# A change to a kernel

A Trainium2 kernel in Tile for eight cores. Each change is traced through the code before it is run; then its result is given, and at the end why.

## The inputs

From the reference program:

~~~python
kernel_name = 'mk_seq_postln_d1_jaxref_r4_1978d0'
~~~

The reference program's inputs, by name, type and shape, before any split over the cores:

~~~text
L0_attn_x: bfloat16 [4, 1024, 256]
L0_attn_Wq: bfloat16 [256, 256]
L0_attn_Wk: bfloat16 [256, 256]
L0_attn_Wv: bfloat16 [256, 256]
L0_attn_Wfc: bfloat16 [256, 256]
L0_ffn_router_weight: bfloat16 [32, 256]
L0_ffn_router_bias: bfloat16 [32]
L0_ffn_gate_w: bfloat16 [32, 128, 256]
L0_ffn_up_w: bfloat16 [32, 128, 256]
L0_ffn_down_w: bfloat16 [32, 256, 128]
L0_ffn_shared_gate_w: bfloat16 [256, 256]
L0_ffn_shared_up_w: bfloat16 [256, 256]
L0_ffn_shared_down_w: bfloat16 [256, 256]
~~~

## The kernel

This version passes the check below. Lines that stand in the diff are not repeated here, as marked.

~~~python
import concourse.bass as bass
from concourse import mybir
from concourse.masks import make_identity
BF = mybir.dt.bfloat16
F32 = mybir.dt.float32
F16 = mybir.dt.float16
I32 = mybir.dt.int32
AF = mybir.ActivationFunctionType
OP = mybir.AluOpType
# ... lines 10 to 29 stand in the diff
        else:
            nc.scalar.activation(out[:, j, :], h(j), AF.Identity, bias=nm[:, j:j + 1], scale=rs[:, j:j + 1])
def kernel(tc, ins, outs):
    nc = tc.nc
    out = outs[0]
    V, A, G, PE = nc.vector, nc.scalar, nc.gpsimd, nc.tensor
    x = ins["L0_attn_x"][:, :, :].rearrange("a b c -> (a b) c")
    gw = ins["L0_ffn_gate_w"][:, :, :].rearrange("e i h -> (e i) h")
    uw = ins["L0_ffn_up_w"][:, :, :].rearrange("e i h -> (e i) h")
    dw = ins["L0_ffn_down_w"][:, :, :].rearrange("e h i -> (e h) i")
    with tc.sbuf_pool(name="sb", bufs=1) as sb, tc.sbuf_pool(name="sm", bufs=1) as sm, \
            tc.tile_pool(name="dr", bufs=1, space=bass.MemoryType.DRAM) as dr, tc.sbuf_pool(name="wk", bufs=3) as wk:
        abp = tc.sbuf_pool(name="ab", bufs=1)
        ab = abp.__enter__()
        xp_ = ab.tile([128, 4, 256], BF, name="xp_")
        wq = ab.tile([128, 2, 256], BF, name="wq")
        wkk = ab.tile([128, 2, 256], BF, name="wkk")
        wv = ab.tile([128, 2, 256], BF, name="wv")
        rb1 = sm.tile([128, 32], BF, name="rb1")
        A.dma_start(out=xp_[:], in_=x.rearrange("(j p) c -> p j c", p=128))
        nc.sync.dma_start(out=wq[:], in_=ins["L0_attn_Wq"][:, :].rearrange("(b p) c -> p b c", p=128))
        A.dma_start(out=wkk[:], in_=ins["L0_attn_Wk"][:, :].rearrange("(b p) c -> p b c", p=128))
        nc.sync.dma_start(out=wv[:], in_=ins["L0_attn_Wv"][:, :].rearrange("(b p) c -> p b c", p=128))
        A.dma_start(out=rb1[:], in_=ins["L0_ffn_router_bias"][:].unsqueeze(0).to_broadcast([128, 32]))
        xT = sb.tile([128, 2, 512], BF, name="xT")
        WqkT = ab.tile([128, 2, 512], BF, name="WqkT")
        WvP = ab.tile([128, 2, 16, 2, 16], BF, name="WvP")
        WfT = ab.tile([128, 2, 256], BF, name="WfT")
        WrT = sb.tile([128, 2, 32], BF, name="WrT")
        sgT = sb.tile([128, 2, 256], BF, name="sgT")
        suT = sb.tile([128, 2, 256], BF, name="suT")
        sdT = sb.tile([128, 2, 256], BF, name="sdT")
        GT = sb.tile([128, 2, 4096], BF, name="GT")
        UT = sb.tile([128, 2, 4096], BF, name="UT")
        DT = sb.tile([128, 8192], BF, name="DT")
        tr = nc.sync.dma_start_transpose
        tr(out=WfT[:], in_=ins["L0_attn_Wfc"][:, :])
        tr(out=WrT[:], in_=ins["L0_ffn_router_weight"][:, :])
        tr(out=sgT[:], in_=ins["L0_ffn_shared_gate_w"][:, :])
        tr(out=suT[:], in_=ins["L0_ffn_shared_up_w"][:, :])
        tr(out=sdT[:], in_=ins["L0_ffn_shared_down_w"][:, :])
        for ck in range(8):
            r5 = slice(512 * ck, 512 * ck + 512)
            r10 = slice(1024 * ck, 1024 * ck + 1024)
            tr(out=GT[:, :, r5], in_=gw[r5, :])
            tr(out=UT[:, :, r5], in_=uw[r5, :])
            tr(out=DT[:, r10].unsqueeze(1), in_=dw[r10, :])
        idb = sb.tile([128, 128], BF, name="idb")
        make_identity(nc, idb[:])
        pi = sm.tile([128, 1], I32, name="pi")
        G.iota(pi[:], pattern=[[0, 1]], base=0, channel_multiplier=1)
        WfP = ab.tile([128, 2, 16, 256], BF, name="WfP")
        G.memset(WfP[:].rearrange("p a b c -> p (a b c)").bitcast(F32), 0.0)
        wz = ab.tile([128, 512], BF, name="wz")
        V.memset(wz[:], 0.0)
        mag = sm.tile([128, 4], F32, name="mag")
        V.memset(mag[:], -0.5)
        dum = sm.tile([128, 4], F32, name="dum")
        A.activation(dum[:], mag[:], AF.Exp)
        idh = sb.tile([128, 128], F16, name="idh")
        V.tensor_copy(idh[:], idb[:])
        pb = sm.tile([128, 2], I32, name="pb")
        V.tensor_single_scalar(out=pb[:, 0:1], in_=pi[:], scalar=1, op=OP.bitwise_and)
        V.tensor_single_scalar(out=pb[:, 1:2], in_=pi[:], scalar=16, op=OP.bitwise_and)
        mo = sm.tile([128, 2], F32, name="mo")
        ms = sm.tile([128, 2], F32, name="ms")
        V.tensor_copy(mo[:, 1:2], pb[:, 0:1])
        V.tensor_scalar(out=ms[:, 1:2], in0=pb[:, 1:2], scalar1=0.0625, scalar2=None, op0=OP.mult)
        V.tensor_scalar(out=mo[:, 0:1], in0=mo[:, 1:2], scalar1=-1.0, scalar2=1.0, op0=OP.mult, op1=OP.add)
        V.tensor_scalar(out=ms[:, 0:1], in0=ms[:, 1:2], scalar1=-1.0, scalar2=1.0, op0=OP.mult, op1=OP.add)
        wfd = dr.tile([256, 256], BF, name="wfd")
        G.dma_start(out=wfd[:, :].rearrange("(k p) o -> p k o", p=128), in_=WfT[:])
        for j in range(4):
            for s2 in range(2):
                G.dma_start(out=WfP[32 * j + 16 * s2:32 * j + 16 * s2 + 16, s2],
                            in_=wfd[:, :].rearrange("(h d) o -> d h o", d=16))
        ng = sm.tile([128, 32], I32, name="ng")
        G.iota(ng[:], pattern=[[1, 32]], base=0, channel_multiplier=0)
        nidx = sm.tile([128, 32], F32, name="nidx")
        G.tensor_scalar(out=nidx[:], in0=ng[:], scalar1=-1e-30, scalar2=None, op0=OP.mult)
        io32 = sm.tile([32, 32], F32, name="io32")
        G.tensor_copy(io32[:], ng[0:32, :])
        ecol = sm.tile([32, 1], F16, name="ecol")
        G.tensor_copy(ecol[:], pi[0:32, :])
        tri = sm.tile([32, 32], F16, name="tri")
# ... lines 115 to 124 stand in the diff
            def bank(shape, dt, name, b):
                return pa.tile(shape, dt, tag=name, name=name, offset=2048 * b)
# ... lines 127 to 160 stand in the diff
                        if T == 0 and o == 1:
# ... lines 162 to 410 stand in the diff
~~~

## The check

Each version is built for the chip and then run in the instruction-level simulator with its race detector on. The run must end, and the outputs must be finite and agree with the reference within bounds. A version can fail by a data race, a semaphore race, a deadlock, NaN or inf, wrong values, a read of memory that it has not written, or a refusal by the build. The simulator fills memory that was never written with NaN and refuses most reads of bytes that still belong to an earlier tile. Tile gives a tile its slot at its first write; tiles of one tag take their slots in the order in which the code first writes them, while other ready work may be reordered; a deadlock over slots is found when the kernel is built. The race detector takes semaphore waits and drains, with what follows from them, as order. Queue order serves between TensorE's matmuls and transposes, except in the row-tile case below; on another engine it does not order a compute instruction's write after an earlier compute instruction's read, whatever the distance. It also counts as data races, when nothing orders them, two engines on one PSUM bank and 32-partition quadrant, reads included; two matmuls from different row tiles of one tiling mode into one bank and quadrant; and two Pool instructions in which different Q7 cores both read or both write the same 16 partitions, the cores being counted from each operand's start partition. A wait on an engine's compute instruction covers its earlier compute instructions. Most reads of SBUF or PSUM bytes last written under another tensor's name are refused, padding included.

## Change 1, to the kernel above

~~~diff
--- before.py
+++ after.py
@@ -10,20 +10,20 @@
 AX = mybir.AxisListType
 def input_shard_spec():
     return {"L0_attn_x": (("core_a", "core_b"), "hbm", None)}
-def layernorm(nc, sm, h, out, mag, tag):
-    st = sm.tile([128, 4, 6], F32, name="st" + tag)
-    mv = sm.tile([128, 4, 2], F32, name="mv" + tag)
-    for j in range(4):
+def layernorm(nc, sm, h, out, mag, tag, nb=4):
+    st = sm.tile([128, nb, 6], F32, name="st" + tag)
+    mv = sm.tile([128, nb, 2], F32, name="mv" + tag)
+    for j in range(nb):
         nc.vector.bn_stats(out=st[:, j, :], in_=h(j))
-    for j in range(4):
+    for j in range(nb):
         nc.vector.bn_aggr(out=mv[:, j, :], in_=st[:, j, :])
-    ve = sm.tile([128, 4], F32, name="ve" + tag)
+    ve = sm.tile([128, nb], F32, name="ve" + tag)
     nc.vector.tensor_scalar(out=ve[:], in0=mv[:, :, 1], scalar1=1e-5, scalar2=None, op0=OP.add)
-    rs = sm.tile([128, 4], F32, name="rs" + tag)
-    nc.gpsimd.tensor_tensor(out=rs[:], in0=ve[:], in1=mag[:], op=OP.pow)
-    nm = sm.tile([128, 4], F32, name="nm" + tag)
+    rs = sm.tile([128, nb], F32, name="rs" + tag)
+    nc.gpsimd.tensor_tensor(out=rs[:], in0=ve[:], in1=mag[:, 0:nb], op=OP.pow)
+    nm = sm.tile([128, nb], F32, name="nm" + tag)
     nc.vector.scalar_tensor_tensor(out=nm[:], in0=mv[:, :, 0], scalar=-1.0, in1=rs[:], op0=OP.mult, op1=OP.mult)
-    for j in range(4):
+    for j in range(nb):
         if j % 2:
             nc.vector.tensor_scalar(out=out[:, j, :], in0=h(j), scalar1=mv[:, j, 0:1], scalar2=rs[:, j:j + 1],
                                     op0=OP.subtract, op1=OP.mult)
@@ -115,10 +115,18 @@
         G.memset(tri[:], 1.0)
         G.affine_select(out=tri[:], in_=tri[:], pattern=[[1, 32]], compare_op=OP.is_gt, fill=0.0, base=0,
                         channel_multiplier=-1)
+        m4 = sm.tile([32, 1], F32, name="m4")
+        G.tensor_scalar(out=m4[:], in0=pi[0:32, :], scalar1=3.5, scalar2=None, op0=OP.is_gt)
+        sel4 = sm.tile([32, 4, 128], F16, name="sel4")
+        G.memset(sel4[:].rearrange("p a b -> p (a b)"), 1.0)
+        G.affine_select(out=sel4[:], in_=sel4[:], pattern=[[-1, 4], [0, 128]], compare_op=OP.is_equal, fill=0.0, base=0,
+                        channel_multiplier=1)
         on1 = sm.tile([128, 1], F16, name="on1")
         G.memset(on1[:], 1.0)
         rb = sm.tile([128, 32], F32, name="rb")
-        G.tensor_copy(rb[:], rb1[:])
+        G.tensor_scalar(out=rb[:], in0=rb1[:], scalar1=0.5, scalar2=None, op0=OP.add)
+        gs = sm.tile([128, 4, 8], F32, name="gs")
+        G.memset(gs[:].rearrange("p j g -> p (j g)"), -1e30)
         x1h = sb.tile([128, 4, 256], F16, name="x1h")
         x1T = sb.tile([128, 2, 512], F16, name="x1T")
         with tc.psum_pool(name="pa", bufs=1) as pa:
@@ -127,34 +135,43 @@
             wm = bank([128, 512], F32, "wm", 3)
             for _ in range(6):
                 PE.matmul(wm[:], lhsT=wz[:, 0:128], rhs=wz[:], start=True, stop=True)
-            tp = [bank([128, 1024], BF, f"tp{i}", i) for i in range(3)]
-            for j in range(4):
-                for k in range(2):
-                    PE.transpose(tp[0][:, 512 * k + 128 * j:512 * k + 128 * j + 128], xp_[:, j, 128 * k:128 * k + 128],
-                                 idb[:])
-            V.tensor_copy(xT[:].rearrange("p k r -> p (k r)"), tp[0][:])
-            for w, o in ((wq, 0), (wkk, 256)):
+            ET = mybir.EngineType
+            with tc.manual_schedule(engines={ET.PE, ET.DVE, ET.Activation}):
+                tp = [bank([128, 1024], BF, f"tp{i}", i) for i in range(3)]
+                for j in range(4):
+                    for k in range(2):
+                        PE.transpose(tp[0][:, 512 * k + 128 * j:512 * k + 128 * j + 128],
+                                     xp_[:, j, 128 * k:128 * k + 128], idb[:])
+                for w, o in ((wq, 0), (wkk, 256)):
+                    for b in range(2):
+                        for k in range(2):
+                            PE.transpose(tp[1][:, 512 * k + o + 128 * b:512 * k + o + 128 * b + 128],
+                                         w[:, b, 128 * k:128 * k + 128], idb[:])
+                V.tensor_copy(xT[:].rearrange("p k r -> p (k r)"), tp[0][:])
+                A.copy(WqkT[:, 0], tp[1][:, 0:512])
+                V.tensor_copy(WqkT[:, 1], tp[1][:, 512:1024])
                 for b in range(2):
                     for k in range(2):
-                        PE.transpose(tp[1][:, 512 * k + o + 128 * b:512 * k + o + 128 * b + 128],
-                                     w[:, b, 128 * k:128 * k + 128], idb[:])
-            A.copy(WqkT[:, 0], tp[1][:, 0:512])
-            V.tensor_copy(WqkT[:, 1], tp[1][:, 512:1024])
-            for b in range(2):
-                for k in range(2):
-                    PE.transpose(tp[2][:, 256 * k + 128 * b:256 * k + 128 * b + 128], wv[:, b, 128 * k:128 * k + 128],
-                                 idb[:])
-            V.tensor_copy(WvP[:].rearrange("p k t o d -> p (k t) o d"),
-                          tp[2][:, 0:512].rearrange("p (t d) -> p t d", d=16).unsqueeze(2).to_broadcast([128, 32, 2, 16]))
-            xq = xT[:].rearrange("p k (q T) -> p k T q", T=4)
-            qk = [bank([128, 512], F32, f"qk{T}", 4 + T) for T in range(4)]
-            QKp = ab.tile([128, 4, 2, 16, 2, 16], F16, name="QKp")
-            QKT = ab.tile([128, 4, 2, 32, 16], F16, name="QKT")
-            K2 = ab.tile([128, 4, 16, 16], F16, name="K2")
-            with tc.manual_schedule(engines={mybir.EngineType.DVE}):
-                for T in range(4):
-                    for k in range(2):
-                        PE.matmul(qk[T][:], lhsT=xq[:, k, T], rhs=WqkT[:, k, :], start=(k == 0), stop=(k == 1))
+                        PE.transpose(tp[2][:, 256 * k + 128 * b:256 * k + 128 * b + 128],
+                                     wv[:, b, 128 * k:128 * k + 128], idb[:])
+                V.tensor_copy(WvP[:].rearrange("p k t o d -> p (k t) o d"),
+                              tp[2][:, 0:512].rearrange("p (t d) -> p t d", d=16).unsqueeze(2)
+                              .to_broadcast([128, 32, 2, 16]))
+                xq = xT[:].rearrange("p k (q T) -> p k T q", T=4)
+                qk = [bank([128, 512], F32, f"qk{T}", 4 + T) for T in range(4)]
+                QKp = ab.tile([128, 4, 2, 16, 2, 16], F16, name="QKp")
+                QKT = ab.tile([128, 4, 2, 32, 16], F16, name="QKT")
+                K2 = ab.tile([128, 4, 16, 16], F16, name="K2")
+                VT = ab.tile([128, 64, 2, 16], F16, name="VT")
+                V2 = ab.tile([128, 64, 32], F16, name="V2")
+                P = ab.tile([128, 2, 4, 8, 16], F16, name="P")
+                Pn = ab.tile([128, 2, 4, 8, 16], F16, name="Pn")
+                PT = ab.tile([128, 2, 4, 4, 32], F16, name="PT")
+                at = ab.tile([128, 16, 4, 4, 4], F16, name="at")
+                xc = xT[:].rearrange("p k (b c n) -> p k c b n", c=4, n=16)
+                S = [None, None]
+                rz = [None, None]
+                def evac(T):
                     for o in range(2):
                         dst = QKp[:, T, :, :, o, :].rearrange("p a h d -> p (a h) d")
                         src = qk[T][:].rearrange("p (n d) -> p n d", d=16)
@@ -162,249 +179,331 @@
                             V.tensor_scalar(out=dst, in0=src, scalar1=mo[:, o:o + 1], scalar2=None, op0=OP.mult)
                         else:
                             A.activation(dst, src, AF.Copy, scale=mo[:, o:o + 1])
-                    V.transpose(QKT[:, T].rearrange("p a i h -> p a h i"), QKp[:, T].rearrange("p a h o d -> p a h (o d)"))
-                    if T % 2 == 1:
-                        kv = QKT[:, T - 1:T + 1, 1].rearrange("p T (i o) h -> p T i o h", o=2)
-                        V.tensor_tensor(out=K2[:, T - 1:T + 1], in0=kv[:, :, :, 0], in1=kv[:, :, :, 1], op=OP.add)
-            vv = [bank([128, 4, 128], F32, f"vv{i}", i) for i in range(4)]
-            VT = ab.tile([128, 64, 2, 16], F16, name="VT")
-            V2 = ab.tile([128, 64, 32], F16, name="V2")
-            xc = xT[:].rearrange("p k (b c n) -> p k c b n", c=4, n=16)
-            for t in range(16):
+                def turn(T):
+                    V.transpose(QKT[:, T].rearrange("p a i h -> p a h i"),
+                                QKp[:, T].rearrange("p a h o d -> p a h (o d)"))
+                def pairs(T):
+                    kv = QKT[:, T:T + 2, 1].rearrange("p T (i o) h -> p T i o h", o=2)
+                    V.tensor_tensor(out=K2[:, T:T + 2], in0=kv[:, :, :, 0], in1=kv[:, :, :, 1], op=OP.add)
+                def scores(hf):
+                    S[hf] = bank([128, 4, 512], F32, f"S{hf}", 4 - 4 * hf)
+                    for Tl in range(2):
+                        T = 2 * hf + Tl
+                        for sp in range(2):
+                            for s2 in range(2):
+                                for c in range(4):
+                                    for j in range(4):
+                                        i = 16 * s2 + 4 * c + 2 * sp
+                                        pj = slice(32 * j, 32 * j + 32)
+                                        q = (Tl * 2 + sp) * 2 + s2
+                                        PE.matmul(S[hf][32 * c:32 * c + 32, j, 16 * q:16 * q + 16],
+                                                  lhsT=QKT[pj, T, 0, i:i + 2, :], rhs=K2[pj, T, i // 2, :],
+                                                  start=(q == 0), stop=False, tile_position=(32 * j, 32 * c),
+                                                  skip_group_check=True)
+                def view(hf):
+                    return S[hf][:, :, 0:128].rearrange("p j (q t) -> p j q t", t=16)
+                def rowmax(hf):
+                    m = wk.tile([128, 4, 8], F16, tag="m", name="m")
+                    V.tensor_reduce(out=m[:], in_=view(hf), axis=AX.X, op=OP.max, negate=True)
+                    for j in range(4):
+                        PE.matmul(S[hf][:, j, 0:128], lhsT=idh[:], rhs=m[:, j].unsqueeze(2).to_broadcast([128, 8, 16]),
+                                  start=False, stop=True, skip_group_check=True)
+                def rowsum(hf):
+                    z = wk.tile([128, 4, 8], F32, tag="z", name="z")
+                    V.tensor_reduce(out=z[:], in_=P[:, hf], axis=AX.X, op=OP.add)
+                    rz[hf] = wk.tile([128, 4, 8], F32, tag="rz", name="rz")
+                    V.reciprocal(rz[hf][:], z[:])
+                def norm(hf):
+                    V.tensor_tensor(out=Pn[:, hf], in0=P[:, hf],
+                                    in1=rz[hf][:].unsqueeze(3).to_broadcast([128, 4, 8, 16]), op=OP.mult)
+                    V.transpose(PT[:, hf], Pn[:, hf].rearrange("p j (q s) t -> p j q (s t)", s=2))
+                def turn_v(hf):
+                    V.transpose(V2[:].rearrange("p (b T) n -> p b T n", T=4)[:, :, 2 * hf:2 * hf + 2],
+                                VT[:].rearrange("p (b T) s t -> p b T (s t)", T=4)[:, :, 2 * hf:2 * hf + 2])
+                def attend(hf):
+                    O = bank([128, 4, 512], F32, f"O{hf}", 4 - 4 * hf)
+                    for Tl in range(2):
+                        T = 2 * hf + Tl
+                        for sp in range(2):
+                            for o in range(2):
+                                for j in range(4):
+                                    for c in range(4):
+                                        pc = slice(32 * c, 32 * c + 32)
+                                        q = (Tl * 2 + sp) * 2 + o
+                                        PE.matmul(O[32 * j:32 * j + 32, c, 16 * q:16 * q + 16],
+                                                  lhsT=V2[pc, j * 16 + sp * 8 + o * 4 + T, :],
+                                                  rhs=PT[pc, hf, j, Tl * 2 + sp, 16 * o:16 * o + 16],
+                                                  start=True, stop=True, tile_position=(32 * c, 32 * j),
+                                                  skip_group_check=True)
+                    return O
+                def keep(hf, O):
+                    for Tl in range(2):
+                        A.copy(at[:, :, :, :, 2 * hf + Tl].rearrange("p h c n -> p c n h"),
+                               O[:, :, 64 * Tl:64 * Tl + 64].rearrange("p c (n h) -> p c n h", h=16))
                 for k in range(2):
-                    for c in range(4):
-                        PE.matmul(vv[t // 4][32 * c:32 * c + 32, t % 4, :], lhsT=WvP[:, k, t].rearrange("p o d -> p (o d)"),
-                                  rhs=xc[:, k, c], start=(k == 0), stop=(k == 1), tile_position=(0, 32 * c),
-                                  skip_group_check=True)
-                if t % 4 == 3:
-                    src = vv[t // 4][:].rearrange("p t (j s n) -> p t j s n", s=2, n=16)
-                    dst = VT[:].rearrange("p (j n) s t -> p t j s n", n=16)
-                    for s2 in range(2):
-                        A.activation(dst[:, t - 3:t + 1, :, s2], src[:, :, :, s2], AF.Copy, scale=ms[:, s2:s2 + 1])
-            P = ab.tile([128, 2, 4, 8, 16], F16, name="P")
-            Pn = ab.tile([128, 2, 4, 8, 16], F16, name="Pn")
-            PT = ab.tile([128, 2, 4, 4, 32], F16, name="PT")
-            at = ab.tile([128, 16, 4, 4, 4], F16, name="at")
-            for hf in range(2):
-                S = bank([128, 4, 512], F32, f"S{hf}", 4 - 4 * hf)
-                for Tl in range(2):
-                    T = 2 * hf + Tl
-                    for sp in range(2):
+                    for T in range(4):
+                        PE.matmul(qk[T][:], lhsT=xq[:, k, T], rhs=WqkT[:, k, :], start=(k == 0), stop=(k == 1))
+                evac(0)
+                turn(0)
+                evac(1)
+                turn(1)
+                pairs(0)
+                vv = [bank([128, 4, 128], F32, f"vv{i}", i) for i in range(4)]
+                for t in range(16):
+                    for k in range(2):
+                        for c in range(4):
+                            PE.matmul(vv[t // 4][32 * c:32 * c + 32, t % 4, :],
+                                      lhsT=WvP[:, k, t].rearrange("p o d -> p (o d)"), rhs=xc[:, k, c], start=(k == 0),
+                                      stop=(k == 1), tile_position=(0, 32 * c), skip_group_check=True)
+                    if t % 4 == 3:
+                        src = vv[t // 4][:].rearrange("p t (j s n) -> p t j s n", s=2, n=16)
+                        dst = VT[:].rearrange("p (j n) s t -> p t j s n", n=16)
                         for s2 in range(2):
-                            for c in range(4):
-                                for j in range(4):
-                                    i = 16 * s2 + 4 * c + 2 * sp
-                                    pj = slice(32 * j, 32 * j + 32)
-                                    q = (Tl * 2 + sp) * 2 + s2
-                                    PE.matmul(S[32 * c:32 * c + 32, j, 16 * q:16 * q + 16],
-                                              lhsT=QKT[pj, T, 0, i:i + 2, :], rhs=K2[pj, T, i // 2, :],
-                                              start=(q == 0), stop=False, tile_position=(32 * j, 32 * c),
-                                              skip_group_check=True)
-                Sv = S[:, :, 0:128].rearrange("p j (q t) -> p j q t", t=16)
-                m = wk.tile([128, 4, 8], F16, tag="m", name="m")
-                V.tensor_reduce(out=m[:], in_=Sv, axis=AX.X, op=OP.max, negate=True)
-                for j in range(4):
-                    PE.matmul(S[:, j, 0:128], lhsT=idh[:],
-                              rhs=m[:, j].unsqueeze(2).to_broadcast([128, 8, 16]), start=False, stop=True,
-                              skip_group_check=True)
-                A.activation(P[:, hf], Sv, AF.Exp, scale=0.25)
-                z = wk.tile([128, 4, 8], F32, tag="z", name="z")
-                V.tensor_reduce(out=z[:], in_=P[:, hf], axis=AX.X, op=OP.add)
-                rz = wk.tile([128, 4, 8], F32, tag="rz", name="rz")
-                V.reciprocal(rz[:], z[:])
-                V.tensor_tensor(out=Pn[:, hf], in0=P[:, hf], in1=rz[:].unsqueeze(3).to_broadcast([128, 4, 8, 16]),
-                                op=OP.mult)
-                V.transpose(PT[:, hf], Pn[:, hf].rearrange("p j (q s) t -> p j q (s t)", s=2))
-                if hf == 0:
-                    V.transpose(V2[:], VT[:].rearrange("p b s t -> p b (s t)"))
-            A.activation(dum[:], P[:, 1, 0, 0, 0:4], AF.Silu)
-            for hf in range(2):
-                O = bank([128, 4, 512], F32, f"O{hf}", 4 - 4 * hf)
-                for Tl in range(2):
-                    T = 2 * hf + Tl
-                    for sp in range(2):
-                        for o in range(2):
-                            for j in range(4):
-                                for c in range(4):
-                                    pc = slice(32 * c, 32 * c + 32)
-                                    q = (Tl * 2 + sp) * 2 + o
-                                    PE.matmul(O[32 * j:32 * j + 32, c, 16 * q:16 * q + 16],
-                                              lhsT=V2[pc, j * 16 + sp * 8 + o * 4 + T, :],
-                                              rhs=PT[pc, hf, j, Tl * 2 + sp, 16 * o:16 * o + 16],
-                                              start=True, stop=True, tile_position=(32 * c, 32 * j),
-                                              skip_group_check=True)
-                    A.copy(at[:, :, :, :, T].rearrange("p h c n -> p c n h"),
-                           O[:, :, 64 * Tl:64 * Tl + 64].rearrange("p c (n h) -> p c n h", h=16))
-            F = [bank([128, 256], F32, f"F{j}", 4 + j) for j in range(4)]
-            for j in range(4):
-                for k in range(2):
-                    PE.matmul(F[j][:, 128 * k:128 * k + 128], lhsT=xT[:, k, 128 * j:128 * j + 128], rhs=idb[:],
-                              start=(k == 0), stop=False, skip_group_check=True)
-            av = at[:].rearrange("p h c n T -> p h (c n T)")
-            with tc.manual_schedule(engines={mybir.EngineType.PE}):
+                            A.activation(dst[:, t - 3:t + 1, :, s2], src[:, :, :, s2], AF.Copy,
+                                         scale=ms[:, s2:s2 + 1])
+                evac(2)
+                scores(0)
+                rowmax(0)
+                A.activation(P[:, 0], view(0), AF.Exp, scale=0.25)
+                evac(3)
+                turn_v(0)
+                turn(2)
+                rowsum(0)
+                norm(0)
+                turn(3)
+                pairs(2)
+                O0 = attend(0)
+                keep(0, O0)
+                scores(1)
+                turn_v(1)
+                rowmax(1)
+                A.activation(P[:, 1], view(1), AF.Exp, scale=0.25)
+                A.activation(dum[:], P[:, 1, 0, 0, 0:4], AF.Silu)
+                rowsum(1)
+                norm(1)
+                F = [bank([128, 256], F32, f"F{j}", 4 + j) for j in range(4)]
+                for j in range(4):
+                    for k in range(2):
+                        PE.matmul(F[j][:, 128 * k:128 * k + 128], lhsT=xT[:, k, 128 * j:128 * j + 128], rhs=idb[:],
+                                  start=(k == 0), stop=False, skip_group_check=True)
+                O1 = attend(1)
+                keep(1, O1)
+                av = at[:].rearrange("p h c n T -> p h (c n T)")
                 for h in range(16):
                     for s2 in range(2):
                         for j in range(4):
                             pj = slice(32 * j, 32 * j + 32)
                             PE.matmul(F[j][64 * s2:64 * s2 + 64, :], lhsT=av[pj, h, :], rhs=WfP[pj, s2, h, :],
-                                      start=False, stop=(h == 15), tile_position=(32 * j, 64 * s2), skip_group_check=True)
+                                      start=False, stop=(h == 15), tile_position=(32 * j, 64 * s2),
+                                      skip_group_check=True)
             layernorm(nc, sm, lambda j: F[j][:], x1h, mag, "a")
             abp.__exit__(None, None, None)
             mop = tc.sbuf_pool(name="mo", bufs=1, reuse_waits="tile")
             mo_ = mop.__enter__()
-            y = bank([128, 4, 256], F32, "y", 4)
-            xp = bank([128, 2, 512], F16, "xp", 0)
-            for j in range(4):
+            y = [bank([128, 2, 256], F32, f"y{h}", 4 + h) for h in range(2)]
+            xp = [bank([128, 512], F16, f"xp{k}", k) for k in range(2)]
+            for k in range(2):
+                for j in range(4):
+                    PE.transpose(xp[k][:, 128 * j:128 * j + 128], x1h[:, j, 128 * k:128 * k + 128], idh[:])
+            A.copy(x1T[:, 0], xp[0][:])
+            V.tensor_copy(x1T[:, 1], xp[1][:])
+            L = bank([128, 4, 32], F32, "L", 2)
+            with tc.high_priority():
                 for k in range(2):
-                    PE.transpose(xp[:, k, 128 * j:128 * j + 128], x1h[:, j, 128 * k:128 * k + 128], idh[:])
-            A.copy(x1T[:, 0], xp[:, 0])
-            V.tensor_copy(x1T[:, 1], xp[:, 1])
-            L = bank([128, 4, 32], F32, "L", 1)
-            for j in range(4):
-                for k in range(2):
-                    PE.matmul(L[:, j, :], lhsT=x1T[:, k, 128 * j:128 * j + 128], rhs=WrT[:, k, :], start=(k == 0),
-                              stop=(k == 1), skip_group_check=True)
-            th = sm.tile([128, 4, 32], F32, name="th")
-            A.activation(th[:], L[:], AF.Tanh, scale=0.5)
-            for j in range(4):
-                PE.matmul(y[:, j, :], lhsT=idh[:], rhs=x1h[:, j, :], start=(j % 2 == 0), stop=False,
-                          skip_group_check=True)
-            def glu(n, gl, ul, d=""):
+                    for j in range(4):
+                        PE.matmul(L[:, j, :], lhsT=x1T[:, k, 128 * j:128 * j + 128], rhs=WrT[:, k, :],
+                                  start=(k == 0 and j == 0), stop=(k == 1), skip_group_check=True)
+                th = sm.tile([128, 4, 32], F32, name="th")
+                A.activation(th[:], L[:], AF.Tanh, scale=0.5)
+            def gate_up(n, gl, ul, mul, sl, hd):
                 g = bank([128, 512], F32, f"g{n}", 2 + n % 2)
                 u = bank([128, 512], F32, f"u{n}", 6 + n % 2)
                 for k in range(2):
                     PE.matmul(g[:], lhsT=gl(k), rhs=x1T[:, k], start=(k == 0), stop=(k == 1))
                 for k in range(2):
                     PE.matmul(u[:], lhsT=ul(k), rhs=x1T[:, k], start=(k == 0), stop=(k == 1))
-                sl = wk.tile([128, 512], F16, tag="sl" + d, name="sl")
                 A.activation(sl[:], g[:], AF.Silu)
-                hd = wk.tile([128, 512], F16, tag="hd" + d, name="hd")
-                V.tensor_tensor(out=hd[:], in0=sl[:], in1=u[:], op=OP.mult)
-                return hd
-            def down(hw, rhs, last=False):
-                for j in range(4):
-                    PE.matmul(y[:, j, :], lhsT=hw[:, 128 * j:128 * j + 128], rhs=rhs, start=False,
-                              stop=last, skip_group_check=True)
-            sh = []
-            for n in range(2):
-                cs = slice(128 * n, 128 * n + 128)
-                sh.append(glu(n, lambda k: sgT[:, k, cs], lambda k: suT[:, k, cs]))
-            for n in range(2):
-                down(sh[n], sdT[:, n, :])
-            sg = sm.tile([128, 4, 32], F32, name="sg")
-            V.tensor_scalar(out=sg[:], in0=th[:], scalar1=0.5, scalar2=0.5, op0=OP.mult, op1=OP.add)
-            sf = sm.tile([128, 4, 4, 8], F32, name="sf")
-            sff = sf[:].rearrange("p j g e -> p j (g e)")
-            V.tensor_tensor(out=sff, in0=sg[:], in1=rb[:].unsqueeze(1).to_broadcast([128, 4, 32]), op=OP.add)
-            g8 = sm.tile([128, 4, 4, 8], F32, name="g8")
-            for j in range(4):
-                for g in range(4):
-                    V.max(out=g8[:, j, g, :], in_=sf[:, j, g, :])
-            gs = sm.tile([128, 4, 4], F32, name="gs")
-            V.tensor_tensor(out=gs[:], in0=g8[:, :, :, 0], in1=g8[:, :, :, 1], op=OP.add)
-            lo = sm.tile([128, 4, 2], F32, name="lo")
-            hi = sm.tile([128, 4, 2], F32, name="hi")
-            V.tensor_tensor(out=lo[:], in0=gs[:, :, 0:2], in1=gs[:, :, 2:4], op=OP.min)
-            V.tensor_tensor(out=hi[:], in0=gs[:, :, 0:2], in1=gs[:, :, 2:4], op=OP.max)
-            t1 = sm.tile([128, 4], F32, name="t1")
-            t2 = sm.tile([128, 4], F32, name="t2")
-            V.tensor_tensor(out=t1[:], in0=lo[:, :, 0], in1=lo[:, :, 1], op=OP.max)
-            V.tensor_tensor(out=t2[:], in0=hi[:, :, 0], in1=hi[:, :, 1], op=OP.min)
-            V.tensor_tensor(out=t1[:], in0=t1[:], in1=t2[:], op=OP.max)
-            gm = sm.tile([128, 4, 4], F32, name="gm")
-            V.tensor_tensor(out=gm[:], in0=gs[:], in1=t1[:].unsqueeze(2).to_broadcast([128, 4, 4]), op=OP.is_ge)
-            tm = sm.tile([128, 4, 4, 8], F32, name="tm")
-            tmf = tm[:].rearrange("p j g e -> p j (g e)")
-            V.tensor_tensor(out=tm[:], in0=sf[:], in1=gm[:].unsqueeze(3).to_broadcast([128, 4, 4, 8]), op=OP.mult)
-            V.tensor_tensor(out=tmf, in0=tmf, in1=nidx[:].unsqueeze(1).to_broadcast([128, 4, 32]), op=OP.add)
-            m8 = sm.tile([128, 4, 8], F32, name="m8")
-            for j in range(4):
-                V.max(out=m8[:, j, :], in_=tmf[:, j, :])
-            sel = sm.tile([128, 4, 32], F16, name="sel")
-            V.tensor_tensor(out=sel[:], in0=tmf, in1=m8[:, :, 3:4].to_broadcast([128, 4, 32]), op=OP.is_ge)
-            cl = bank([32, 64], F32, "cl", 1)
-            for j in range(4):
-                PE.matmul(cl[:, 0:1], lhsT=sel[:, j, :], rhs=on1[:], start=(j == 0), stop=(j == 3),
-                          skip_group_check=True)
-            act = sm.tile([32, 1], F16, name="act")
-            V.tensor_scalar(out=act[:], in0=cl[:, 0:1], scalar1=0.5, scalar2=None, op0=OP.is_gt)
-            actf = sm.tile([32, 1], F32, name="actf")
-            V.tensor_scalar(out=actf[:], in0=cl[:, 0:1], scalar1=0.5, scalar2=None, op0=OP.is_gt)
-            PE.matmul(cl[:, 2:3], lhsT=tri[:], rhs=act[:], start=True, stop=True, skip_group_check=True)
-            pos = sm.tile([32, 1], F32, name="pos")
-            V.tensor_copy(pos[:], cl[:, 2:3])
-            oh = sm.tile([32, 33], F16, name="oh")
-            V.tensor_scalar(out=oh[:, 0:32], in0=io32[:], scalar1=pos[:, 0:1], scalar2=actf[:, 0:1], op0=OP.is_equal,
-                            op1=OP.mult)
-            PE.matmul(cl[0:1, 4:36], lhsT=ecol[:], rhs=oh[:, 0:32], start=True, stop=True, skip_group_check=True)
-            PE.matmul(cl[0:1, 36:37], lhsT=act[:], rhs=on1[0:32, :], start=True, stop=True, skip_group_check=True)
-            lst = sm.tile([1, 33], I32, name="lst")
-            V.tensor_copy(lst[:], cl[0:1, 4:37])
-            w = sm.tile([128, 4, 32], F32, name="w")
-            V.tensor_tensor(out=w[:], in0=sel[:], in1=sg[:], op=OP.mult)
-            ws = sm.tile([128, 4], F32, name="ws")
-            V.tensor_reduce(out=ws[:], in_=w[:], axis=AX.X, op=OP.add)
-            V.tensor_scalar(out=ws[:], in0=ws[:], scalar1=1e-20, scalar2=0.4, op0=OP.add, op1=OP.mult)
-            V.reciprocal(ws[:], ws[:])
-            w16 = sm.tile([128, 4, 32], F16, name="w16")
-            V.tensor_tensor(out=w16[:], in0=w[:], in1=ws[:].unsqueeze(2).to_broadcast([128, 4, 32]), op=OP.mult)
-            wp = bank([32, 512], F16, "wp", 0)
-            for j in range(4):
-                PE.transpose(wp[:, 128 * j:128 * j + 128], w16[:, j, :], idh[:])
-            wT = sb.tile([32, 512], F16, name="wT")
-            V.tensor_copy(wT[:], wp[:])
-            wl = bank([32, 512], F32, "wl", 0)
-            PE.matmul(wl[:], lhsT=oh[:, 0:32], rhs=wT[:], start=True, stop=True)
-            wls = sb.tile([32, 512], F16, name="wls")
-            V.tensor_copy(wls[:], wl[:])
-            wld = dr.tile([32, 512], F16, name="wld")
-            nc.sync.dma_start(out=wld[:, :], in_=wls[:])
-            wbs = mo_.tile([128, 28, 512], F16, name="wbs")
-            for c in range(7):
-                nc.sync.dma_start(out=wbs[:, 4 * c:4 * c + 4, :],
-                                  in_=wld[4 * c + 4:4 * c + 8, :].unsqueeze(0).to_broadcast([128, 4, 512]))
-            cnt = nc.values_load(lst[0:1, 32:33], min_val=0, max_val=32)
+                if mul is V:
+                    V.tensor_tensor(out=hd[:], in0=sl[:], in1=u[:], op=OP.mult)
+                else:
+                    uc = wk.tile([128, 512], F16, tag="uc", name="uc")
+                    A.copy(uc[:], u[:])
+                    G.tensor_tensor(out=hd[:], in0=sl[:], in1=uc[:], op=OP.mult)
+            def down(hw, rhs, halves=(0, 1), last=False):
+                for h in halves:
+                    for j in range(2):
+                        c0 = 128 * (2 * h + j if len(halves) == 2 else j)
+                        PE.matmul(y[h][:, j, :], lhsT=hw[:, c0:c0 + 128], rhs=rhs, start=False, stop=last,
+                                  skip_group_check=True)
             GTv = GT[:].rearrange("p k (e i) -> p k e i", i=128)
             UTv = UT[:].rearrange("p k (e i) -> p k e i", i=128)
             DTv = DT[:].rearrange("p (e h) -> p e h", h=256)
-            def expert(i, d):
-                ev = PE.value_load(lst[0:1, i:i + 1], min_val=0, max_val=31)
-                e = bass.ds(ev, 1)
-                hd = glu(i, lambda k: GTv[:, k, e, :], lambda k: UTv[:, k, e, :], d)
+            early = []
+            for n in range(2):
+                cs = slice(128 * n, 128 * n + 128)
+                sl = wk.tile([128, 512], F16, tag="sl", name="sl")
+                hd = sm.tile([128, 512], F16, name=f"hs{n}")
+                gate_up(n, lambda k: sgT[:, k, cs], lambda k: suT[:, k, cs], G, sl, hd)
+                early.append(hd)
+            for h in range(2):
+                for j in range(2):
+                    PE.matmul(y[h][:, j, :], lhsT=idh[:], rhs=x1h[:, 2 * h + j, :], start=(j == 0), stop=False,
+                              skip_group_check=True)
+            first = []
+            for n in range(4):
+                sl = wk.tile([128, 512], F16, tag="sl", name="sl")
+                hd = sm.tile([128, 512], F16, name=f"hf{n}")
+                gate_up(2 + n, lambda k: GTv[:, k, n, :], lambda k: UTv[:, k, n, :], G, sl, hd)
+                first.append(hd)
+                if n < 2:
+                    down(early[n], sdT[:, n, :])
+            with tc.high_priority():
+                sf = sm.tile([128, 4, 4, 8], F32, name="sf")
+                sff = sf[:].rearrange("p j g e -> p j (g e)")
+                V.scalar_tensor_tensor(out=sff, in0=th[:], scalar=0.5,
+                                       in1=rb[:].unsqueeze(1).to_broadcast([128, 4, 32]), op0=OP.mult, op1=OP.add)
+                g8 = sm.tile([128, 4, 4, 8], F32, name="g8")
+                for j in range(4):
+                    for g in range(4):
+                        V.max(out=g8[:, j, g, :], in_=sf[:, j, g, :])
+                V.tensor_tensor(out=gs[:, :, 0:4], in0=g8[:, :, :, 0], in1=g8[:, :, :, 1], op=OP.add)
+                gt = sm.tile([128, 4, 8], F32, name="gt")
+                for j in range(4):
+                    V.max(out=gt[:, j, :], in_=gs[:, j, :])
+                gm = sm.tile([128, 4, 4], F32, name="gm")
+                V.tensor_tensor(out=gm[:], in0=gs[:, :, 0:4], in1=gt[:, :, 1:2].to_broadcast([128, 4, 4]), op=OP.is_ge)
+                tm = sm.tile([128, 4, 4, 8], F32, name="tm")
+                tmf = tm[:].rearrange("p j g e -> p j (g e)")
+                V.tensor_tensor(out=tm[:], in0=sf[:], in1=gm[:].unsqueeze(3).to_broadcast([128, 4, 4, 8]), op=OP.mult)
+                V.tensor_tensor(out=tmf, in0=tmf, in1=nidx[:].unsqueeze(1).to_broadcast([128, 4, 32]), op=OP.add)
+                m8 = sm.tile([128, 4, 8], F32, name="m8")
+                for j in range(4):
+                    V.max(out=m8[:, j, :], in_=tmf[:, j, :])
+                sel = sm.tile([128, 4, 32], F16, name="sel")
+                V.tensor_tensor(out=sel[:], in0=tmf, in1=m8[:, :, 3:4].to_broadcast([128, 4, 32]), op=OP.is_ge)
+                cl = bank([32, 64], F32, "cl", 1)
+                for j in range(4):
+                    PE.matmul(cl[:, 0:1], lhsT=sel[:, j, :], rhs=on1[:], start=(j == 0), stop=(j == 3),
+                              skip_group_check=True)
+                act = sm.tile([32, 1], F16, name="act")
+                V.tensor_scalar(out=act[:], in0=cl[:, 0:1], scalar1=0.5, scalar2=m4[:, 0:1], op0=OP.is_gt, op1=OP.mult)
+                actf = sm.tile([32, 1], F32, name="actf")
+                V.tensor_scalar(out=actf[:], in0=cl[:, 0:1], scalar1=0.5, scalar2=m4[:, 0:1], op0=OP.is_gt, op1=OP.mult)
+                PE.matmul(cl[:, 2:3], lhsT=tri[:], rhs=act[:], start=True, stop=True, skip_group_check=True)
+                pos = sm.tile([32, 1], F32, name="pos")
+                V.tensor_copy(pos[:], cl[:, 2:3])
+                oh = sm.tile([32, 32], F16, name="oh")
+                V.tensor_scalar(out=oh[:], in0=io32[:], scalar1=pos[:, 0:1], scalar2=actf[:, 0:1], op0=OP.is_equal,
+                                op1=OP.mult)
+                PE.matmul(cl[0:1, 4:36], lhsT=ecol[:], rhs=oh[:], start=True, stop=True, skip_group_check=True)
+                PE.matmul(cl[0:1, 36:37], lhsT=act[:], rhs=on1[0:32, :], start=True, stop=True, skip_group_check=True)
+                lst = sm.tile([1, 33], I32, name="lst")
+                V.tensor_copy(lst[:], cl[0:1, 4:37])
+                sg = sm.tile([128, 4, 32], F32, name="sg")
+                G.tensor_scalar(out=sg[:], in0=th[:], scalar1=0.5, scalar2=0.5, op0=OP.mult, op1=OP.add)
+                w = sm.tile([128, 4, 32], F32, name="w")
+                V.tensor_tensor(out=w[:], in0=sel[:], in1=sg[:], op=OP.mult)
+                ws = sm.tile([128, 4], F32, name="ws")
+                V.tensor_reduce(out=ws[:], in_=w[:], axis=AX.X, op=OP.add)
+                V.tensor_scalar(out=ws[:], in0=ws[:], scalar1=1e-20, scalar2=0.4, op0=OP.add, op1=OP.mult)
+                V.reciprocal(ws[:], ws[:])
+                w16 = sm.tile([128, 4, 32], F16, name="w16")
+                V.tensor_tensor(out=w16[:], in0=w[:], in1=ws[:].unsqueeze(2).to_broadcast([128, 4, 32]), op=OP.mult)
+                wp = bank([32, 512], F16, "wp", 0)
+                for j in range(4):
+                    PE.transpose(wp[:, 128 * j:128 * j + 128], w16[:, j, :], idh[:])
+                wT = sb.tile([32, 512], F16, name="wT")
+                V.tensor_copy(wT[:], wp[:])
+                wl = bank([32, 512], F32, "wl", 0)
+                PE.matmul(wl[:], lhsT=oh[:], rhs=wT[:], start=True, stop=True)
+                wls = sb.tile([32, 512], F16, name="wls")
+                V.tensor_copy(wls[:], wl[:])
+            wld = dr.tile([32, 512], F16, name="wld")
+            nc.sync.dma_start(out=wld[:, :], in_=wls[:])
+            NS = 14
+            wbs = mo_.tile([128, 28, 512], F16, name="wbs")
+            for a, b in ((17, 20), (0, 4), (4, 8), (8, 12), (12, 14), (20, 24), (24, 28)):
+                nc.sync.dma_start(out=wbs[:, a:b, :],
+                                  in_=wld[a:b, :].unsqueeze(0).to_broadcast([128, b - a, 512]))
+            tc.no_sync_barrier()
+            cnt = nc.values_load(lst[0:1, 32:33], min_val=0, max_val=28)
+            def slot(i):
+                ev = nc.values_load(lst[0:1, i:i + 1], engines=(ET.PE,), min_val=0, max_val=31,
+                                    skip_runtime_bounds_check_because="the list holds expert numbers")
+                return bass.ds(ev, 1)
+            def weight(hd, lhsT, n, tag):
+                wb = bank([128, 512], F32, f"wb{n}", n % 2)
+                PE.matmul(wb[:], lhsT=lhsT, rhs=wT[:], start=True, stop=True)
+                hw = sm.tile([128, 512], F16, name=tag)
+                V.tensor_tensor(out=hw[:], in0=hd[:], in1=wb[:], op=OP.mult)
+                return hw
+            fw = [weight(first[n], sel4[:, n, :], n, f"fw{n}") for n in range(4)]
+            def full(i, d):
+                e = slot(i)
+                sl = wk.tile([128, 512], F16, tag="sl" + d, name="sl")
+                hd = wk.tile([128, 512], F16, tag="hd" + d, name="hd")
+                gate_up(6 + i, lambda k: GTv[:, k, e, :], lambda k: UTv[:, k, e, :], V, sl, hd)
+                if i < 17:
+                    wb = bank([128, 512], F32, f"wbd{i}", i % 2)
+                    PE.matmul(wb[:], lhsT=oh[:, i:i + 1].to_broadcast([32, 128]), rhs=wT[:], start=True, stop=True)
+                    src = wb[:]
+                else:
+                    src = wbs[:, i, :]
                 hw = wk.tile([128, 512], F16, tag="hw" + d, name="hw")
-                if i < 4:
-                    wb = bank([128, 512], F32, f"wb{i}", i % 2)
-                    PE.matmul(wb[:], lhsT=oh[:, i:i + 1].to_broadcast([32, 128]), rhs=wT[:], start=True, stop=True)
-                    V.tensor_tensor(out=hw[:], in0=hd[:], in1=wb[:], op=OP.mult)
-                else:
-                    V.tensor_tensor(out=hw[:], in0=hd[:], in1=wbs[:, i - 4, :], op=OP.mult)
+                V.tensor_tensor(out=hw[:], in0=hd[:], in1=src, op=OP.mult)
                 return hw, DTv[:, e, :]
-            def run(i0, i1, prev):
-                for i in range(i0, i1):
-                    cur = expert(i, str(max(0, i0 - 12) // 4))
+            fill = [[0, 1], [2], [3], []]
+            for n, (a, b) in enumerate(((14, 17), (17, 20), (20, 24), (24, 28))):
+                with tc.If(cnt > a) as cmp:
+                    prev = None
+                    for i in range(a, b):
+                        cur = full(i, str(n))
+                        if prev is not None:
+                            down(*prev)
+                        prev = cur
+                    for f in fill[n]:
+                        down(fw[f], DTv[:, f, :])
+                    down(*prev)
+                if fill[n]:
+                    with cmp.Else():
+                        for f in fill[n]:
+                            down(fw[f], DTv[:, f, :])
+            ob = [mo_.tile([128, 2, 256], BF, name=f"ob{h}") for h in range(2)]
+            every = [mo_.tile([128, 8, 512], BF, name=f"every{h}") for h in range(2)]
+            of = out[:, :, :].rearrange("a b c -> (a b) c").rearrange("(r j p) c -> j p r c", p=128, j=4)
+            for h in range(2):
+                hs = slice(256 * h, 256 * h + 256)
+                prev = None
+                for q in range(NS // 2):
+                    n = 2 * q + h * NS
+                    es = [slot(2 * q + z) for z in range(2)]
+                    g = bank([128, 2, 256], F32, f"gh{h}{q}", 2 + q % 2)
+                    u = bank([128, 2, 256], F32, f"uh{h}{q}", 6 + q % 2)
+                    for dst, W in ((g, GTv), (u, UTv)):
+                        for z in range(2):
+                            for k in range(2):
+                                PE.matmul(dst[:, z, :], lhsT=W[:, k, es[z], :], rhs=x1T[:, k, hs], start=(k == 0),
+                                          stop=(k == 1), skip_group_check=True)
+                    sl = wk.tile([128, 2, 256], F16, tag="sl", name="sl")
+                    A.activation(sl[:], g[:], AF.Silu)
+                    hd = wk.tile([128, 2, 256], F16, tag="hd", name="hd")
+                    V.tensor_tensor(out=hd[:], in0=sl[:], in1=u[:], op=OP.mult)
+                    hw = wk.tile([128, 2, 256], F16, tag="hw", name="hw")
+                    V.tensor_tensor(out=hw[:], in0=hd[:], in1=wbs[:, 2 * q:2 * q + 2, hs], op=OP.mult)
                     if prev is not None:
-                        down(*prev)
-                    prev = cur
-                if i1 == 32:
-                    down(*prev)
-                    return
-                with tc.If(cnt > i1) as cmp:
-                    run(i1, i1 + 4, prev)
-                with cmp.Else():
-                    down(*prev)
-            run(0, 16, None)
-            ob = sb.tile([128, 4, 256], BF, name="ob")
-            layernorm(nc, sm, lambda j: y[:, j, :], ob, mag, "b")
-        tc.no_sync_barrier()
-        every = mo_.tile([128, 8, 1024], BF, name="every")
-        with tc.collective(replica_groups=[list(range(8))], shared_outs=[every[:]], sems=1) as cc:
-            (recv,) = cc.sems
-            cc.remote_dma_broadcast_einops(every[:], ob[:].rearrange("p j c -> p (j c)"), remote_sem=recv,
-                                           repeat="R p f -> S p R f")
-            cc.wait_inc(recv, 16, acquire=[every[:]])
-        of = out[:, :, :].rearrange("a b c -> (a b) c").rearrange("(r p) c -> p r c", p=128)
-        ev = every[:].rearrange("p r (j c) -> p (r j) c", j=4)
-        for n in range(4):
-            eng = nc.sync if n % 2 == 0 else nc.scalar
-            eng.dma_start(out=of[:, 8 * n:8 * n + 8], in_=ev[:, 8 * n:8 * n + 8])
+                        for z in range(2):
+                            down(prev[0][:, z, :], DTv[:, prev[1][z], :], halves=(h,))
+                    prev = (hw, es)
+                for z in range(2):
+                    down(prev[0][:, z, :], DTv[:, prev[1][z], :], halves=(h,), last=True)
+                layernorm(nc, sm, lambda j: y[h][:, j, :], ob[h], mag, f"b{h}", 2)
+                with tc.collective(replica_groups=[list(range(8))], shared_outs=[every[h][:]], sems=1) as cc:
+                    (recv,) = cc.sems
+                    cc.remote_dma_broadcast_einops(every[h][:], ob[h][:].rearrange("p j c -> p (j c)"), remote_sem=recv,
+                                                   repeat="R p f -> S p R f")
+                    cc.wait_inc(recv, 16, acquire=[every[h][:]])
+                ev = every[h][:].rearrange("p r (j c) -> p j r c", j=2)
+                for j in range(2):
+                    eng = nc.scalar if h == 1 and j == 1 else nc.sync
+                    eng.dma_start(out=of[2 * h + j], in_=ev[:, j])
         mop.__exit__(None, None, None)
~~~

### Trace

1. Hunks in diff order.
   - `layernorm` gains `nb=4`. Its tiles become `[128, nb, ...]`, and `mag[:, 0:nb]` feeds the pow.
   - New tiles `m4`, `sel4` and `gs`; `rb` now carries +0.5.
   - The attention front moves into `tc.manual_schedule(engines={ET.PE, ET.DVE, ET.Activation})`. It is cut into helpers (`evac`, `turn`, `pairs`, `scores`, `rowmax`, `rowsum`, `norm`, `turn_v`, `attend`, `keep`) called in a new order. Banks: `tp` 0-2, `wm` 3, `qk` 4-7, `vv` 0-3, `S0` and `O0` 4-7, `S1` and `O1` 0-3, `F` 4-7.
   - `y` splits into banks 4 and 5, `xp` into banks 0 and 1, and `L` moves to bank 2.
   - `glu` becomes `gate_up`, with a GpSimd multiply path through `uc`.
   - Experts 0 to 3 run statically, the list starts at expert 4, and the `If` blocks are now flat.
   - The output is sent in two halves, with one collective each.

2. `layernorm`. With `nb=4` nothing changes in shape. With `nb=2`, `mag[:, 0:2]` matches `ve` of `[128, 2]`, and `rs[:, j:j + 1]` stops at 1. The tags "a", "b0" and "b1" give distinct names. Closed.

3. Constants.
   - `sel4` keeps 1 where p - a = 0, so slice n selects row n of `wT` for all 128 output partitions.
   - `m4` is 1 for p >= 4, which drops experts 0 to 3 from the list.
   - `gs` is filled with -1e30 in all 8 columns before columns 0 to 3 are overwritten, so `V.max` over 8 values reads written memory. `gt[:, :, 1:2]` is then the second largest of four group sums, the same threshold that the removed min/max network formed.
   - `rb` + 0.5 + 0.5*tanh equals the old sigmoid plus bias.

4. Front transposes. `tp[0]` and `tp[1]` are filled on PE, then read by `V.tensor_copy(xT...)`, by `A.copy(WqkT[:, 0], ...)` and by the second V copy. PE goes on to `tp[2]` in bank 2, which needs nothing later. The qk loop writes `qk[0..3]` in banks 4 to 7, each with k=0 start and k=1 stop. The groups interleave across banks, never within one, so no `first_mm` clears a neighbour's bits.

5. `vv` in banks 0 to 3. `vv[0]` needs `tp[0]` read (the V copy, early) and `vv[3]` needs `wm` finished. `vv[1]` needs both readers of `tp[1]`, and `vv[2]` needs the WvP copy. All of these precede `evac(0)` in their own engines' order. The `ms` copies run on ScalarE after `evac(1)`. No cycle here.

6. `scores(0)`. The line is `S[hf] = bank([128, 4, 512], F32, f"S{hf}", 4 - 4 * hf)`. With hf=0 the offset is 2048*4. The size is 4*512*4 = 8192 bytes, so the tile covers banks 4, 5, 6 and 7. These are the bytes of `qk0`, `qk1`, `qk2` and `qk3`; `qk[3]` stands alone in bank 7. Its first write comes with Tl=0, sp=0, s2=0, c=0, j=0. The question is whether all four `qk` tiles have been read by then.

7. Readers of each `qk`, in code order:
   - `evac(0)`: o=0 on ScalarE, o=1 on VectorE (the branch `if T == 0 and o == 1:`).
   - `evac(1)`: both on ScalarE, before the `vv` loop.
   - `evac(2)`: both on ScalarE, directly before `scores(0)`.
   - `evac(3)`: both on ScalarE, but it stands after `scores(0)`, `rowmax(0)` and `A.activation(P[:, 0], view(0), AF.Exp, scale=0.25)`.

   So the last reads of `qk[3]` come after the first write of the tile that takes bank 7.

8. Can ScalarE run `evac(3)` ahead of the exp? The block lists `ET.Activation` among its engines, so ScalarE keeps code order: `evac(2)`, exp of half 0, `evac(3)`. The Trainium skill (PSUM) also calls the ScalarE queue strict FIFO. The exp therefore must finish issuing before `evac(3)` can.

9. What the exp needs. It reads `view(0)`, that is `S[0][:, :, 0:128]`, written by the 128 score matmuls of half 0 and then by the four `idh` matmuls in `rowmax(0)`. Those wait for `V.tensor_reduce(out=m[:], in_=view(hf), ...)`, which itself waits for the scores. So the exp depends on the first write into `S0`.

10. What the first write into `S0` needs. A slot is granted at first write, and bytes that overlap an earlier live tile are granted only after that tile's release. The release of `qk3` depends on all its accessors, `evac(3)` included. The chain is: `S0` write -> release of `qk3` -> `evac(3)` -> ScalarE order behind the exp -> `S0` written. It closes on itself.

11. Does a narrower footprint escape it? The score columns use 16*q up to 16*7+16 = 128 of each bank, with j = 0 to 3 selecting the bank, so j=3 really writes bank 7. Column disjointness gives no way out either: `evac(3)` reads all 512 columns of `qk[3]`. Nor can PE defer the scores, since no reader of `S0` can pass without them.

12. Remaining places in the front.
    - `O0` in banks 4 to 7 needs `S0` released; its last reader is the exp of half 0, earlier on ScalarE.
    - `S1` in banks 0 to 3 needs the `vv` copies, which stand before `evac(2)`.
    - `F` needs `keep(0, O0)`, which stands before the exp of half 1.
    - `O1` needs the exp of half 1, also earlier.

    Only the `S0`/`qk3` pair is out of order. Row tiles: in `S` the bank is j and the row tile is 32*j, and in `O` the bank is c and the row tile is 32*c, so no bank takes two row tiles.

13. Back part.
    - `wbs` is written for 0 to 14, 17 to 20, 20 to 24 and 24 to 28. Rows 14 to 16 stay unwritten, and `if i < 17` sends them through `wb` instead. Closed.
    - `gate_up` with `mul` = G copies `u` into SBUF as `uc` before GpSimd reads it, so GpSimd never touches PSUM.
    - Fill lists [0, 1], [2], [3] run on both branches, and the last block has none to run, so each static expert is added once.
    - Unused list positions give expert 0 with a zero `oh` column, hence zero weight.
    - `y[h]` opens with start at j=0 only, and every later matmul into the bank has start false.

14. Weighing. The back part shows nothing that fails first. The front holds a cycle that does not depend on data or timing: PE waits at the first `S0` matmul for bank 7, while ScalarE stands at the exp, with the reads that free bank 7 queued behind it. Were the write allowed without the wait, `evac(3)` would read bytes already given to `S0`; but slots are granted only on release, so the cycle is met first, when the kernel is built. The forecast is a deadlock.

Verdict before the run: it deadlocks (chance of passing: 5 in 100).

### Result

The version deadlocked.

~~~text
concourse.bass_interp.DeadlockException: Deadlock detected!
Tile S0_427 (needed by I-428, InstMatmult from kernel.py::199) is waiting for a slot of tag 'S0' (without tag= or offset=, a tile's tag is its name) of pool 'pa' (bufs=1); live tiles on the bytes of that tag's free slots: qk3_260.
If tiles on the same bytes must be live at the same time, give one of them other bytes, for example with offset= or a larger ring window.
Core 0, ins I-429, InstMatmult from kernel.py::199 deadlocked waiting for instruction I-428, InstMatmult from kernel.py::199 to start in instruction I-429
Core 0, ins I-430, InstMatmult from kernel.py::199 deadlocked waiting for instruction I-429, InstMatmult from kernel.py::199 to start in instruction I-430
Core 0, ins I-432, InstMatmult from kernel.py::199 deadlocked waiting for instruction I-430, InstMatmult from kernels/tile_own_8
~~~

## Trying a fix

Steps 7 to 10 found this fault: `S0_427`, first written by matmul I-428, waits on `qk3_260`, the tile that `evac(3)` reads after the exp of half 0. A repair must put `evac(3)` ahead of that exp; moving the call keeps the banks and the manual schedule.

~~~diff
--- before.py
+++ after.py
@@ -263,8 +263,8 @@
                                          scale=ms[:, s2:s2 + 1])
                 evac(2)
+                evac(3)
                 scores(0)
                 rowmax(0)
                 A.activation(P[:, 0], view(0), AF.Exp, scale=0.25)
-                evac(3)
                 turn_v(0)
                 turn(2)
~~~

`evac(3)` needs only the finished `qk[3]` matmuls and `mo`, so ScalarE can release bank 7 before the first `S0` write. `turn(3)` still follows it, and the later tiles on banks 0 to 7 have their last readers earlier in every engine's order. No bytes or counts are added. The main risk is a second fault, hidden by the deadlock, in the rewritten back part: the flat `If` blocks or the two collectives. A pass is the likelier outcome. Chance of passing: 77 in 100.

The patched version passed the check.

The pass confirms that the moved call breaks the cycle. The patch cures the fault for the check but was not run on a chip. It gives up having the exp of half 0 ahead of `evac(3)` on ScalarE. "A repair must put `evac(3)` ahead of that exp" is too strict: by the code, giving `S0` banks 0 to 3 and `S1` banks 4 to 7 would also part `S0` from `qk[3]`, which this run does not test.

## Why change 1 failed

A tile placed by offset gets its first write only after the last use of the tiles written earlier on its bytes. Tile's settled rule for overlapping tiles gives this, and the message bears it out. Before the change, all `qk` copies stood in the T loop ahead of the first `S` write and its exp, and `manual_schedule` held VectorE alone there, so no written order put a copy behind that exp.

On a chip. The build stops while the instructions are being ordered, so no program exists and nothing reaches a chip.

The trace in hindsight. The forecast was right, and steps 6 to 10 decided it. The message lists no live tile but the one of bank 7, which fits `evac(0)` to `evac(2)` having freed the other three. The result also agrees with step 14 on when the cycle is met: at the build. The failing run stopped before the back part in step 13 could be tested; the patched version ran it as the change wrote it and passed.

To carry over. When a change puts engines under manual order and splits work into reordered helpers, list for every PSUM tile the last use, on each engine, of each earlier tile on its banks, and check that no such use stands, on its own engine, behind an instruction that needs the new tile, directly or through other instructions.
